# A change to a kernel

A Trainium2 kernel in raw Bass. Each change is traced through the code before it is run; then its result is given, and at the end why.

## The inputs

From the reference program:

~~~python
kernel_name = 'mk_seq_postln_d1_jaxref_r2_e5f0d8'
~~~

The reference program's inputs, by name, type and shape:

~~~text
L0_attn_x: float32 [2, 4096, 512]
L0_attn_h_filter: float32 [4, 512]
L0_attn_g_filter: float32 [4, 512]
L0_attn_h_synth: float32 [4, 512]
L0_attn_g_synth: float32 [4, 512]
L0_attn_norm_gamma: float32 [512]
L0_attn_norm_beta: float32 [512]
L0_ffn_w_gate: int32 [1536, 512]
L0_ffn_w_up: int32 [1536, 512]
L0_ffn_w_down: int32 [512, 1536]
~~~

## The kernel

This version passes the check below. Parts that the changes do not touch are left out, as marked.

~~~python
from contextlib import ExitStack
import concourse.bass as bass
from concourse import mybir
P = 128
BATCHES, SEQ, C = 2, 4096, 512
HID = 1536
NC = C // P
NH = HID // P
TOK = 1024
PER_BATCH = SEQ // TOK
ITERS = BATCHES * PER_BATCH
BLK = 512
SUBS = TOK // P
DSUB = BLK // P
M1 = TOK // 2
M2 = TOK // 4
XW = TOK + 6
LW = M1 + 2
QW = M2 + 3
HEAD = 32
LN_EPS = 1e-5
ATTN_EPS = 1e-6
X1_SCALE = 2048.0
H_SCALE = 0.125
WSCALE = 1.0 / 127.0
PIECES = 12
PW = HID
F32 = mybir.dt.float32
F16 = mybir.dt.float16
I32 = mybir.dt.int32
ALU = mybir.AluOpType
ACT = mybir.ActivationFunctionType
# ... lines 33 to 74 stand in the diff
        (THEN, "turn", 0), (THEN, "turn", 1), (THIS, "conv1", 3), (THIS, "out1", 3), (THEN, "turn", 2),
# ... lines 76 to 82 stand in the diff
                 [("synth1a", _c), ("synth1b", _c)]
FIRST_NORM = []
# ... lines 85 to 92 stand in the diff
              out):
    q_dram = nc.dram_tensor("q_scratch", [P, BATCHES, NC, SEQ // 4 + 3], F32, kind="Internal").ap()
    h2_dram = nc.dram_tensor("h2_scratch", [P, BATCHES, NC, SEQ // 4 + 3], F32, kind="Internal").ap()
    with ExitStack() as ctx:
        def sb(name, shape, dt=F32):
            return ctx.enter_context(nc.sbuf_tensor(name, shape, dt))
        def sem(name):
            return ctx.enter_context(nc.semaphore(name))
        w16 = sb("w16", [P, PIECES * PW], F16)
        coef = sb("coef", [P, NC, NCOEF])
        gamma_b = sb("gamma_b", [P, C])
        beta_b = sb("beta_b", [P, C])
        edge_sb = sb("edge_sb", [P, 2 * ITERS])
        ident = sb("ident", [P, P])
        mask = sb("mask", [P, P])
        zeros = sb("zeros", [P, 16])
        minus_half = sb("minus_half", [P, 1])
        eps1 = sb("eps1", [P, 1])
        xa = sb("xa", [P, NC, XW])
        l1 = sb("l1", [P, NC, LW])
        l2 = sb("l2", [P, NC, M2])
        h2 = sb("h2", [P, NC, M2])
        keys = sb("keys", [P, NC, M2])
        kv_sum = sb("kv_sum", [P, NC * P])
# ... lines 117 to 123 left out
        xb = sb("xb", [P, NC, XW])
# ... lines 125 to 127 left out
        h1 = h1_mem[:, :].rearrange("p (c n) -> p c n", c=NC)
# ... lines 129 to 132 left out
        s_chan = sb("s_chan", [P, NC, TOK])
        x1 = sb("x1", [P, SUBS, C])
        junk = sb("junk", [P, C], F16)
        st1 = sb("st1", [P, SUBS, 6])
        mv1 = sb("mv1", [P, SUBS, 2])
        rs1 = sb("rs1", [P, SUBS, 2])
        rs2 = sb("rs2", [P, SUBS, 6])
# ... lines 140 to 145 left out
        gate_s = sb("gate_s", [P, 2, BLK])
        h_f = sb("h_f", [P, 2, BLK])
        z = sb("z", [P, DSUB, C])
        rs3 = sb("rs3", [P, DSUB, 6])
        minus_part = sb("minus_part", [P, 1])
        ps_gu = [[ctx.enter_context(nc.psum_tensor(f"ps_{n}{k}", [P, BLK], F32)) for n in ("gate", "up")]
                 for k in range(2)]
        ps_d = [ctx.enter_context(nc.psum_tensor(f"ps_down{k}", [P, C], F32)) for k in range(2)]
        ps_x = ctx.enter_context(nc.psum_tensor("ps_x", [P, 512], F32))
        ps_y = ctx.enter_context(nc.psum_tensor("ps_y", [P, 512], F32))
        ld_const, zero_pads = sem("ld_const"), sem("zero_pads")
        ld_w = [sem(f"ld_w{n}") for n in range(3)]
        ld_xa = [sem(f"ld_xa{c}") for c in range(NC)]
        ld_xb, ld_q, ld_h2 = sem("ld_xb"), sem("ld_q"), sem("ld_h2")
        ld_xt = [sem(f"ld_xt{n}") for n in range(4)]
        st_q, st_h2 = sem("st_q"), sem("st_h2")
        st_out = [sem(f"st_out{t}") for t in range(DSUB)]
        set_dve, set_pool, coef_ready, w_cast = sem("set_dve"), sem("set_pool"), sem("coef_ready"), sem("w_cast")
        sums_zero = sem("sums_zero")
        l1_first, band2_first, low1_step, band2_step = (sem("l1_first"), sem("band2_first"), sem("low1_step"),
                                                        sem("band2_step"))
        exp_done, keys_step, turned, turn_out = sem("exp_done"), sem("keys_step"), sem("turned"), sem("turn_out")
        kv_ready, kv_added, blocks_step = sem("kv_ready"), sem("kv_added"), sem("blocks_step")
        diag_ready, conv1_ready, conv2_ready = sem("diag_ready"), sem("conv1_ready"), sem("conv2_ready")
# ... lines 170 to 176 stand in the diff
                                                           sem("var2"), sem("rstd2"), sem("shift2"))
        x1_ready, x1_turned, x1_hi_ready, x1_lo_ready = (sem("x1_ready"), sem("x1_turned"), sem("x1_hi_ready"),
                                                         sem("x1_lo_ready"))
        gu_ready, silu_done, h_mul, hi_done, lo_done = (sem("gu_ready"), sem("silu_done"), sem("h_mul"),
                                                        sem("hi_done"), sem("lo_done"))
        d_ready, z_done, nmean3, z_squares = sem("d_ready"), sem("z_done"), sem("nmean3"), sem("z_squares")
        var3, rstd3, shift3, out_done = sem("var3"), sem("rstd3"), sem("shift3"), sem("out_done")
        def hold(eng, semaphore, value):
            eng.wait_ge(semaphore, value)
            eng.nop(nofuse=True)
        def before(steps):
            def run(names, index, batch):
                for name, n in names:
                    if name in steps:
                        steps[name](index, batch, n)
            return run
        def diag(n):
            return z[:, n // 4, (n % 4) * P:(n % 4 + 1) * P]
        def before_analyses(eng, steps):
            def analysis(a, batch=0):
                for which, name, n in OPEN:
                    if name not in steps:
                        continue
                    if which is THIS:
                        steps[name](a, batch, n)
                    elif not first(a):
                        steps[name](a - 1, 0, n)
            analysis(0)
            analysis(1)
# ... lines 206 to 214 stand in the diff
            body(2, 0, True, True)
            body(3, 0, False, True)
            with eng.Fori(PER_BATCH, ITERS - 1) as i:
                body(i, 1, False, False)
            body(ITERS - 1, 1, False, True)
        def beside(b, k, i, batch, analysis, last, steps):
            for which, name, n in BESIDE.get((b, k), []):
                if name not in steps:
                    continue
                if which is NOW:
# ... lines 225 to 232 stand in the diff
            def load_xa(a, c):
                sp.dma_start(xa[:, c, :], x_chan[:, bass.ds(a, 1), c, :]).then_inc(ld_xa[c], 16)
            def low1(a, batch, p):
                if isinstance(a, int) and a == ITERS - 1:
                    return
                hold(sp, low1_step, (2 * a + p) * N_LOW1 + 6)
                load_xa(a + 1, 2 * p)
                load_xa(a + 1, 2 * p + 1)
            def keys_store(a, batch, _):
                at = (a - PER_BATCH * batch) * M2 + 1
                hold(sp, band2_step, (a + 1) * NC * N_BAND2)
                sp.dma_start(h2_dram[:, batch, :, bass.ds(at, M2)], h2[:, :, :]).then_inc(st_h2, 16)
                hold(sp, keys_step, (a + 1) * N_KEYS)
                sp.dma_start(q_dram[:, batch, :, bass.ds(at, M2)], keys[:, :, :]).then_inc(st_q, 16)
            def load_xb(j):
                sp.dma_start(xb[:, :, :], x_chan[:, bass.ds(j, 1), :, :].rearrange("p a c n -> p (a c) n")
                             ).then_inc(ld_xb, 16)
            def load_bands(j, batch):
                at = (j - PER_BATCH * batch) * M2
                hold(sp, st_q, 16 * PER_BATCH * (batch + 1))
                hold(sp, st_h2, 16 * PER_BATCH * (batch + 1))
                sp.dma_start(q_in[:, :, :], q_dram[:, batch, :, bass.ds(at, QW)]).then_inc(ld_q, 16)
                sp.dma_start(h2_in[:, :, :], h2_dram[:, batch, :, bass.ds(at, QW)]).then_inc(ld_h2, 16)
            def load_xt(j, t):
                sp.dma_start(xt[:, t % 4, :], x_tok[bass.ds(j * TOK + t * P, P), :]).then_inc(ld_xt[t % 4], 16)
            def after_norm2(j, batch, t):
                if isinstance(j, int) and j == ITERS - 1 and t >= 4:
                    return
                hold(sp, r_ready, SUBS * j + t + 1)
                load_xt(j + (t + 4) // SUBS, (t + 4) % SUBS)
            def load_weights(a, batch, _):
                if isinstance(a, int) and a == PER_BATCH:
                    return
                for n in range(3):
                    if not first(a):
                        hold(sp, w_cast, 3 * a)
                    sp.dma_start(stage[:, n * PW:(n + 1) * PW], weights[:, bass.ds((a * 3 + n) * PW, PW)]
                                 ).then_inc(ld_w[n], 16)
            def out1(a, batch, c):
                if c == 3:
                    low1(a, batch, 1)
            def first_bands(a, batch, _):
                if isinstance(a, int) and a == PER_BATCH - 1:
                    hold(sp, zero_pads, 64)
# ... lines 277 to 283 stand in the diff
            for dst, src in ((coef[:, :, 0:16], taps), (edge_sb[:, :], edge), (ident[:, :], identity),
                             (mask[:, :], block_mask), (head_of[:, :, :], head_mask),
                             (spread[:, :, :], head_spread), (gamma_b[:, :], gamma), (beta_b[:, :], beta)):
                sp.dma_start(dst, src).then_inc(ld_const, 16)
            hold(sp, set_dve, 1)
            for dram in (q_dram, h2_dram):
                for at, width in ((0, 1), (SEQ // 4 + 1, 2)):
                    sp.dma_start(dram[:, :, :, at:at + width], zeros[:, 0:8 * width].rearrange(
                        "p (b c w) -> p b c w", b=BATCHES, c=NC), allow_slow_non_contiguous=True
                        ).then_inc(zero_pads, 16)
            load_xb(0)
            before_analyses(sp, {**steps, "out1": out1, "weights": load_weights, "kv": first_bands})
            run(FIRST_NORM, 0, 0)
            def body(i, batch, analysis, last):
                more = not (last and batch == 1)
# ... lines 299 to 307 stand in the diff
                            B = 2 * i + b
                            hold(sp, out_done, DSUB * B + t + 1)
                            sp.dma_start(out[bass.ds(B * BLK + t * P, P), :], z[:, t, :]).then_inc(st_out[t], 16)
            iterations(sp, body)
            for t in range(DSUB):
                hold(sp, st_out[t], 16 * (2 * ITERS + 1))
        @block.tensor
# ... lines 315 to 329 stand in the diff
                    mm = pe.transpose(bank[:, n * P:(n + 1) * P], src, ident[:, :])
                mm.then_inc(turned, 1)
            def kv(a, batch, _):
                pe.wait_ge(turn_out, NC * (a + 1))
                for c in range(NC):
                    for n in range(2):
                        mm = pe.matmul(ps_x[:, c * P:(c + 1) * P], kvt[:, c, n * P:(n + 1) * P],
                                       kvt[:, c, (2 + n) * P:(3 + n) * P], start=(n == 0), stop=(n == 1))
                mm.then_inc(kv_ready, 1)
# ... lines 339 to 346 stand in the diff
                    mm = pe.matmul(ps_y[0:HEADS, 0:QW], z_heads[:, c, :], q_in[:, c, :], start=(c == 0),
                                   stop=(c == NC - 1))
                mm.then_inc(den_ready, 1)
# ... lines 350 to 357 stand in the diff
                    pe.wait_ge(att_done, NC * j + c)
                pe.matmul(ps_y[:, 0:QW], spread[:, c, :], den[:, :], start=True, stop=True)
                pe.matmul(ps_x[:, 0:QW], kv_blocks[:, c, :], q_in[:, c, :], start=True, stop=True
# ... lines 361 to 372 stand in the diff
            def norm3(j, batch, t):
                s = SUBS * j + t
                pe.wait_ge(x1_ready, s + 1)
                if t == 0:
# ... lines 377 to 384 stand in the diff
            steps = {"turn": turn, "kv": kv, "dens": dens, "attend": attend, "norm1": norm1, "norm3": norm3}
            def gate_up(B, b, k):
                if k == 0:
                    pe.wait_ge(x1_hi_ready, DSUB * (B + 1))
                    pe.wait_ge(x1_lo_ready, DSUB * (B + 1))
                pe.wait_ge(h_mul, NH * B + k + 1)
                for g in range(2):
                    for c in range(NC):
                        w = w16[:, (g * NC + c) * PW + k * P:(g * NC + c) * PW + (k + 1) * P]
                        pe.matmul(ps_gu[k % 2][g][:, :], w, x1_hi[:, b, c, :], start=(c == 0), stop=False)
                        mm = pe.matmul(ps_gu[k % 2][g][:, :], w, x1_lo[:, b, c, :], start=False, stop=(c == NC - 1))
                mm.then_inc(gu_ready, 1)
            def down(B, t):
                pe.wait_ge(z_done, DSUB * B + t + 1)
                for k in range(NH):
                    if t == 0 and k >= NH - 3:
                        pe.wait_ge(hi_done, NH * B + k + 1)
                        pe.wait_ge(lo_done, NH * B + k + 1)
                    elif t == 0 and k == 0:
                        pe.wait_ge(hi_done, NH * B + NH - 3)
                        pe.wait_ge(lo_done, NH * B + NH - 3)
                    w = w16[:, 2 * NC * PW + k * C:2 * NC * PW + (k + 1) * C]
                    pe.matmul(ps_d[t % 2][:, :], h_hi[:, k, t * P:(t + 1) * P], w, start=(k == 0), stop=False)
                    mm = pe.matmul(ps_d[t % 2][:, :], h_lo[:, k, t * P:(t + 1) * P], w, start=False,
                                   stop=(k == NH - 1))
                mm.then_inc(d_ready, 1)
            def body(i, batch, analysis, last):
                for b in range(2):
                    for k in range(NH):
                        gate_up(2 * i + b, b, k)
                        beside(b, k, i, batch, analysis, last, steps)
                    for t in range(DSUB):
                        beside(b, NH + t, i, batch, analysis, last, steps)
# ... lines 418 to 427 left out
            def conv2(a, batch, c):
                pe.wait_ge(low1_step, (2 * a + 2) * N_LOW1)
# ... lines 430 to 436 left out
            before_analyses(pe, {**steps, "conv1": conv1, "conv2": conv2})
            run = before(steps)
            run(FIRST_MIX + FIRST_NORM, 0, 0)
            pe.wait_ge(w_cast, PIECES)
            iterations(pe, body)
        @block.scalar
        def _(act):
            def first_tap(dst, src, c, tap, done):
                nc.scalar.activation(dst, src, ACT.Copy, scale=coef[:, c, tap:tap + 1]).then_inc(done, 1)
            def low1(a, batch, p):
                for c in (2 * p, 2 * p + 1):
                    act.wait_ge(ld_xa[c], 16 * (a + 1))
                    if c == 0 and not first(a):
                        act.wait_ge(band2_step, NC * N_BAND2 * a)
                    first_tap(l1[:, c, :], xa[:, c, 0:2 * LW - 1:2], c, H0, l1_first)
            def band2(a, batch, c):
                act.wait_ge(low1_step, (2 * a + c // 2 + 1) * N_LOW1)
                if c == 0 and not first(a):
                    act.wait_ge(keys_step, N_KEYS * a)
                    act.wait_ge(turned, NC * a)
                    act.wait_ge(st_h2, 16 * a)
                first_tap(l2[:, c, :], l1[:, c, 0:2 * M2 - 1:2], c, H0, band2_first)
                first_tap(h2[:, c, :], l1[:, c, 0:2 * M2 - 1:2], c, G0, band2_first)
            def exp(a, batch, _):
                act.wait_ge(band2_step, NC * N_BAND2 * (a + 1))
                nc.scalar.activation(keys[:, :, :], keys[:, :, :], ACT.Exp).then_inc(exp_done, 1)
# ... lines 463 to 470 stand in the diff
            def high1(j, batch, p):
# ... lines 472 to 481 stand in the diff
            def synth2(j, batch, c):
# ... lines 483 to 489 stand in the diff
            def attend(j, batch, c):
                act.wait_ge(qk_ready, NC * j + c + 1)
                if not (isinstance(j, int) and NC * j + c < 2):
                    act.wait_ge(syn2_step, N_SYN2 * (NC * j + c - 1))
                nc.scalar.activation(att[:, c % 2, :], ps_y[:, 0:QW], ACT.Copy).then_inc(rden_out, 1)
            def normq(j, batch, t):
                act.wait_ge(nmean2, SUBS * j + t + 1)
                nc.scalar.activation(junk[:, :], x1[:, t, :], ACT.Square, bias=rs2[:, t, 1:2],
                                     accum_out=rs2[:, t, 2:3]).then_inc(r_squares, 1)
            def normx(j, batch, t):
                act.wait_ge(shift2, SUBS * j + t + 1)
                act.wait_ge(r_squares, SUBS * j + t + 1)
                nc.scalar.activation(x1[:, t, :], x1[:, t, :], ACT.Identity, bias=rs2[:, t, 5:6],
                                     scale=rs2[:, t, 4:5]).then_inc(x1_ready, 1)
            def norm3(j, batch, t):
                act.wait_ge(x1_turned, SUBS * j + t + 1)
                nc.scalar.activation(x1_hi[:, t // DSUB, :, (t % DSUB) * P:(t % DSUB + 1) * P],
                                     ps_y[:, :].rearrange("p (c n) -> p c n", c=NC), ACT.Copy
                                     ).then_inc(x1_hi_ready, 1)
            early = {"low1": low1, "band2": band2, "high1": high1, "attend": attend, "synth2": synth2,
                     "norm3": norm3}
            late = {"exp": exp, "turn": turn, "normq": normq, "normx": normx}
            def out1(a, batch, c):
                half = LW // 2
                act.wait_ge(conv1_ready, 2 * a + c - 1)
                nc.scalar.activation(l1[:, c, 0:half], ps_gu[c - 2][0][:, 0:half], ACT.Copy)
                nc.scalar.activation(l1[:, c, half:LW], ps_gu[c - 2][1][:, 0:half], ACT.Copy
                                     ).then_inc(l1_first, 1)
            def out2(a, batch, c):
                act.wait_ge(conv2_ready, 2 * a + c - 1)
                for g, band in enumerate((l2, h2)):
                    nc.scalar.activation(band[:, c, :], ps_d[c - 2][:, g * M2:(g + 1) * M2], ACT.Copy
                                         ).then_inc(band2_first, 1)
            def cast_weights(a, batch, _):
                if isinstance(a, int) and a == PER_BATCH:
                    return
                for n in range(3):
                    act.wait_ge(ld_w[n], 16 * (a + 1))
                    nc.scalar.activation(w16[:, bass.ds((a * 3 + n) * PW, PW)], stage[:, n * PW:(n + 1) * PW],
                                         ACT.Copy).then_inc(w_cast, 1)
            act.wait_ge(coef_ready, 6)
            before_analyses(act, {**early, **late, "out1": out1, "out2": out2, "cast": cast_weights})
            run = before({**early, **late})
            run(FIRST_MIX + FIRST_NORM, 0, 0)
            def normalise(B, t):
                act.wait_ge(shift3, DSUB * B + t + 1)
                nc.scalar.activation(z[:, t, :], z[:, t, :], ACT.Identity, bias=rs3[:, t, 5:6],
                                     scale=rs3[:, t, 4:5]).then_inc(out_done, 1)
            def body(i, batch, analysis, last):
                for b in range(2):
                    B = 2 * i + b
                    for k in range(NH):
# ... lines 542 to 544 left out
                        beside(b, k, i, batch, analysis, last, early)
                        act.wait_ge(h_mul, NH * B + k + 3)
                        nc.scalar.activation(h_hi[:, k, :], h_f[:, k % 2, :], ACT.Copy).then_inc(hi_done, 1)
                        beside(b, k, i, batch, analysis, last, late)
                    for t in range(DSUB):
                        beside(b, NH + t, i, batch, analysis, last, early)
                        if t > 0:
                            normalise(B, t - 1)
                        beside(b, NH + t, i, batch, analysis, last, late)
# ... lines 554 to 559 left out
        def _(pool):
# ... lines 561 to 569 left out
            def norm1(j, batch, t):
                s = SUBS * j + t
# ... lines 572 to 580 left out
            def norm1_and_x(j, batch, t):
                xbeta(j, batch, t)
                norm1(j, batch, t)
            def norm2(j, batch, t):
                pool.wait_ge(r_ready, SUBS * j + t + 1)
                nc.gpsimd.tensor_tensor(rs2[:, t, 1:2], rs2[:, t, 0:1], minus_part[:, :], ALU.mult
                                        ).then_inc(nmean2, 1)
            def scale_and_shift(rs, n, squares, eps, shrink, var, rstd, shift):
                hold(pool, squares, n)
# ... lines 590 to 595 left out
            def normq(j, batch, t):
                scale_and_shift(rs2[:, t, :], SUBS * j + t + 1, r_squares, LN_EPS, X1_SCALE ** -2,
                                var2, rstd2, shift2)
            steps = {"norm1": norm1_and_x, "norm2": norm2, "normq": normq}
            before(steps)(FIRST_NORM, 0, 0)
            def body(i, batch, analysis, last):
                for b in range(2):
                    for k in range(NH + DSUB):
                        beside(b, k, i, batch, analysis, last, steps)
# ... lines 605 to 614 left out
        def _(dve):
# ... lines 616 to 620 left out
            for dst, a, b in ((S12, S0 + 1, S0 + 2), (S01, S0, S0 + 1), (S23, S0 + 2, S0 + 3),
                              (T12, T0 + 1, T0 + 2), (T01, T0, T0 + 1), (T23, T0 + 2, T0 + 3)):
# ... lines 623 to 627 left out
            def tap(acc, src, c, n, add=None):
                return V.scalar_tensor_tensor(out=acc, in0=src, scalar=coef[:, c, n:n + 1],
                                              in1=acc if add is None else add, op0=ALU.mult, op1=ALU.add)
# ... lines 631 to 633 left out
            def pair_taps(dst, src, p, g, j, first_done, step, base):
                for k in range(1, 4):
                    for u in range(2):
# ... lines 637 to 641 left out
                        tap(dst[:, c, :], src[:, c, k:k + 2 * LW - 1:2], c, g + k).then_inc(step, 1)
# ... lines 643 to 645 left out
            def low1(a, batch, p):
                pair_taps(l1, xa, p, H0, a, l1_first, low1_step, (2 * a + p) * N_LOW1)
            def band2(a, batch, c):
                n = (NC * a + c) * N_BAND2
                dve.wait_ge(low1_step, (2 * a + c // 2 + 1) * N_LOW1)
                dve.wait_ge(band2_first, 2 * (NC * a + c + 1))
                for k in range(1, 4):
                    for which, (band, g) in enumerate(((l2, H0), (h2, G0))):
                        if k > 1:
                            dve.wait_ge(band2_step, n + 2 * (k - 1) + which - 1)
                        tap(band[:, c, :], l1[:, c, k:k + 2 * M2 - 1:2], c, g + k).then_inc(band2_step, 1)
                dve.wait_ge(band2_step, n + 5)
                if c == 0 and not first(a):
                    dve.wait_ge(turned, NC * a)
                    dve.wait_ge(st_q, 16 * a)
                V.tensor_scalar(keys[:, c, :], l2[:, c, :], 0.0, None, ALU.min).then_inc(band2_step, 1)
            def keys_sum(a, batch, _):
                dve.wait_ge(exp_done, a + 1)
                for c in range(NC):
                    V.scalar_tensor_tensor(out=keys[:, c, :], in0=l2[:, c, :], scalar=0.0, in1=keys[:, c, :],
                                           op0=ALU.max, op1=ALU.add, accum_out=z_part[:, c:c + 1]
                                           ).then_inc(keys_step, 1)
                dve.wait_ge(keys_step, N_KEYS * a + NC)
                V.tensor_tensor(z_sum[:, :], z_sum[:, :], z_part[:, :], ALU.add).then_inc(keys_step, 1)
            def kv(a, batch, _):
                dve.wait_ge(kv_ready, a + 1)
                V.tensor_tensor(kv_sum[:, :], ps_x[:, :], kv_sum[:, :], ALU.add).then_inc(kv_added, 1)
            def blocks(a, batch, _):
                dve.wait_ge(kv_added, PER_BATCH * (batch + 1))
                V.tensor_tensor(kv_blocks[:, :, :], kv_sum[:, :].rearrange("p (c n) -> p c n", c=NC),
                                mask[:, None, :].to_broadcast([P, NC, P]), ALU.mult).then_inc(blocks_step, 1)
                dve.wait_ge(keys_step, N_KEYS * PER_BATCH * (batch + 1))
# ... lines 678 to 680 left out
            def high1(j, batch, p):
                pair_taps(h1, xb, p, G0, j, h1_first, high1_step, (2 * j + p) * N_HIGH1)
            def dens(j, batch, _):
# ... lines 684 to 687 left out
            def attend(j, batch, c):
                dve.wait_ge(rden_out, NC * j + c + 1)
                V.tensor_tensor(att[:, c % 2, :], ps_x[:, 0:QW], att[:, c % 2, :], ALU.mult).then_inc(att_done, 1)
            def synth2(j, batch, c):
                n = (NC * j + c) * N_SYN2
                u = M2 + 1
                a_, h_ = att[:, c % 2, :], h2_in[:, c, :]
                odd, even = low[:, c % 2, 0:2 * u - 1:2], low[:, c % 2, 1:2 * u:2]
                dve.wait_ge(low_first, 2 * (NC * j + c + 1))
                tap(even, h_[:, 1:1 + u], c, T12).then_inc(syn2_step, 1)
                tap(odd, h_[:, 1:1 + u], c, T23).then_inc(syn2_step, 1)
                dve.wait_ge(syn2_step, n + 1)
                tap(even, h_[:, 2:2 + u], c, T0 + 3).then_inc(syn2_step, 1)
                dve.wait_ge(att_done, NC * j + c + 1)
                dve.wait_ge(syn2_step, n + 2)
                tap(odd, a_[:, 0:u], c, S01).then_inc(syn2_step, 1)
                dve.wait_ge(syn2_step, n + 3)
                tap(even, a_[:, 0:u], c, S0).then_inc(syn2_step, 1)
                dve.wait_ge(syn2_step, n + 4)
                tap(odd, a_[:, 1:1 + u], c, S23).then_inc(syn2_step, 1)
                dve.wait_ge(syn2_step, n + 5)
                tap(even, a_[:, 1:1 + u], c, S12).then_inc(syn2_step, 1)
                dve.wait_ge(syn2_step, n + 7)
                tap(even, a_[:, 2:2 + u], c, S0 + 3).then_inc(syn2_step, 1)
# ... lines 712 to 745 stand in the diff
            def norm1(j, batch, t):
                s = SUBS * j + t
                dve.wait_ge(s_ready, s + 1)
                V.bn_stats(st1[:, t, :], ps_x[:, :]).then_inc(s_stats, 1)
                aggregate(mv1[:, t, :], st1[:, t, :], s_stats, s + 1).then_inc(s_mv, 1)
                dve.wait_ge(s_mv, s + 1)
                V.scalar_tensor_tensor(out=x1[:, t, :], in0=ps_x[:, :], scalar=mv1[:, t, 0:1],
                                       in1=gamma_b[:, :], op0=ALU.subtract, op1=ALU.mult).then_inc(s_centred, 1)
            def norm2(j, batch, t):
                s = SUBS * j + t
                dve.wait_ge(s_centred, s + 1)
                dve.wait_ge(x_beta, s + 1)
                dve.wait_ge(rstd1, s + 1)
                V.scalar_tensor_tensor(out=x1[:, t, :], in0=x1[:, t, :], scalar=rs1[:, t, 1:2],
                                       in1=xt[:, t % 4, :], op0=ALU.mult, op1=ALU.add,
                                       accum_out=rs2[:, t, 0:1]).then_inc(r_ready, 1)
            def norm3(j, batch, t):
                dve.wait_ge(x1_hi_ready, SUBS * j + t + 1)
                cols = slice((t % DSUB) * P, (t % DSUB + 1) * P)
                V.tensor_tensor(x1_lo[:, t // DSUB, :, cols], ps_y[:, :].rearrange("p (c n) -> p c n", c=NC),
                                x1_hi[:, t // DSUB, :, cols], ALU.subtract).then_inc(x1_lo_ready, 1)
            steps = {"low1": low1, "band2": band2, "keys": keys_sum, "kv": kv, "blocks": blocks, "high1": high1,
                     "dens": dens, "attend": attend, "synth2": synth2, "synth1a": synth1a, "synth1b": synth1b,
                     "norm1": norm1, "norm2": norm2, "norm3": norm3}
            def out1(a, batch, c):
                dve.wait_ge(l1_first, NC * a + c + 1)
                edges(l1[:, c, :], a).then_inc(low1_step, N_LOW1 // 2)
            def out2(a, batch, c):
                dve.wait_ge(band2_first, 2 * (NC * a + c + 1))
                V.tensor_scalar(keys[:, c, :], l2[:, c, :], 0.0, None, ALU.min).then_inc(band2_step, N_BAND2)
            def kv_add(a, batch, _):
                kv(a, batch, 0)
                if isinstance(a, int) and a == PER_BATCH - 1:
                    blocks(a, batch, 0)
                    dve.wait_ge(blocks_step, N_BLOCKS)
# ... lines 781 to 783 left out
            before_analyses(dve, {**{name: steps[name] for name in steps if name != "kv"}, "out1": out1,
                                  "out2": out2, "kv_add": kv_add})
            run = before(steps)
            run(FIRST_MIX + FIRST_NORM, 0, 0)
            def body(i, batch, analysis, last):
                for b in range(2):
                    B = 2 * i + b
                    for k in range(NH):
# ... lines 792 to 796 left out
                        beside(b, k, i, batch, analysis, last, steps)
# ... lines 798 to 800 left out
                    for t in range(DSUB):
                        n = DSUB * B + t
                        beside(b, NH + t, i, batch, analysis, last, steps)
# ... lines 804 to 810 left out
def kernel(L0_attn_x, L0_attn_h_filter, L0_attn_g_filter, L0_attn_h_synth, L0_attn_g_synth,
# ... lines 812 to 818 left out
    x_chan = np.stack([padded[:, j // PER_BATCH, :, j % PER_BATCH * TOK:j % PER_BATCH * TOK + XW]
# ... lines 820 to 830 left out
    edge[:, 0::PER_BATCH, 0] = 0.0
    edge[:, PER_BATCH - 1::PER_BATCH, 1] = 0.0
# ... lines 833 to 849 left out
~~~

## The check

Each version is built for the chip and then run in the instruction-level simulator with its race detector on. The run must end, and the outputs must be finite and agree with the reference within bounds. A version can fail by a data race, a semaphore race, a deadlock, NaN or inf, wrong values, a read of memory that it has not written, or a refusal by the build. The simulator fills memory that was never written with NaN and refuses most reads of bytes that still belong to an earlier tile. The race detector takes semaphore waits and drains, with what follows from them, as order. Queue order serves between TensorE's matmuls and transposes, except in the row-tile case below; on another engine it does not order a compute instruction's write after an earlier compute instruction's read, whatever the distance. It also counts as data races, when nothing orders them, two engines on one PSUM bank and 32-partition quadrant, reads included; two matmuls from different row tiles of one tiling mode into one bank and quadrant; and two Pool instructions in which different Q7 cores both read or both write the same 16 partitions, the cores being counted from each operand's start partition. A wait on an engine's compute instruction covers its earlier compute instructions. Most reads of SBUF or PSUM bytes last written under another tensor's name are refused, padding included.

## Change 1, to the kernel above

~~~diff
--- before.py
+++ after.py
@@ -33,42 +33,40 @@
 H0, G0, S0, T0 = 0, 4, 8, 12
 S12, S01, S23, T12, T01, T23 = 16, 17, 18, 19, 20, 21
 NCOEF = 22
-NEXT, NOW, ANA = "next iteration", "this iteration", "analysis"
+NEXT, NOW, ANA, LATE = "next iteration", "this iteration", "analysis", "close of the former analysis"
 BESIDE = {
-    (0, 0): [(NOW, "norm2", 4), (NOW, "normq", 4), (NOW, "norm1", 6)],
-    (0, 1): [(NOW, "normx", 4), (NOW, "norm2", 5), (NOW, "normq", 5), (NOW, "norm1", 7),
-             (ANA, "low1", 0)],
-    (0, 2): [(NOW, "norm3", 4), (NOW, "normx", 5), (NOW, "norm2", 6), (NOW, "normq", 6)],
-    (0, 3): [(NOW, "norm3", 5), (NOW, "normx", 6), (NOW, "norm2", 7), (NOW, "normq", 7),
-             (ANA, "low1", 1)],
-    (0, 4): [(NOW, "norm3", 6), (NOW, "normx", 7), (NEXT, "high1", 0)],
-    (0, 5): [(NOW, "norm3", 7)],
-    (0, 6): [(NEXT, "dens", 0)],
-    (0, 7): [(NEXT, "high1", 1)],
-    (0, 8): [(NEXT, "attend", 0), (NEXT, "synth2", 0)],
-    (0, 9): [(NEXT, "synth1a", 0)],
-    (0, 11): [(NEXT, "synth1b", 0)],
-    (0, 12): [(NEXT, "attend", 1), (NEXT, "synth2", 1)],
-    (0, 13): [(NEXT, "synth1a", 1)],
-    (0, 14): [(NEXT, "synth1b", 1)],
-    (0, 15): [(NEXT, "attend", 2), (NEXT, "synth2", 2)],
-    (1, 0): [(NEXT, "synth1a", 2)],
-    (1, 1): [(NEXT, "synth1b", 2)],
-    (1, 2): [(NEXT, "attend", 3), (NEXT, "synth2", 3)],
-    (1, 3): [(NEXT, "synth1a", 3)],
-    (1, 5): [(NEXT, "synth1b", 3), (ANA, "band2", 0)],
-    (1, 6): [(ANA, "band2", 1)],
-    (1, 7): [(NEXT, "norm1", 0), (ANA, "band2", 2)],
-    (1, 8): [(NEXT, "norm2", 0), (NEXT, "normq", 0), (NEXT, "norm1", 1), (ANA, "band2", 3), (ANA, "exp", 0)],
-    (1, 9): [(NEXT, "normx", 0), (NEXT, "norm2", 1), (NEXT, "normq", 1), (NEXT, "norm1", 2)],
-    (1, 10): [(NEXT, "norm3", 0), (NEXT, "normx", 1), (NEXT, "norm2", 2), (NEXT, "normq", 2),
-              (NEXT, "norm1", 3), (ANA, "keys", 0)],
-    (1, 11): [(NEXT, "norm3", 1), (NEXT, "normx", 2), (NEXT, "norm2", 3), (NEXT, "normq", 3)],
-    (1, 12): [(NEXT, "norm3", 2), (NEXT, "normx", 3), (ANA, "turn", 0), (ANA, "turn", 1), (ANA, "turn", 2),
-              (ANA, "turn", 3)],
-    (1, 13): [(ANA, "kv", 0), (NEXT, "norm3", 3), (ANA, "blocks", 0)],
-    (1, 14): [(NEXT, "norm1", 4)],
-    (1, 15): [(NEXT, "norm1", 5)],
+    (0, 0): [(NOW, "norm1", 4), (LATE, "keys", 0)],
+    (0, 1): [(NOW, "norm2", 4), (NOW, "normq", 4), (NOW, "norm1", 5)],
+    (0, 2): [(NOW, "normx", 4), (NOW, "norm2", 5), (NOW, "normq", 5), (ANA, "low1", 0)],
+    (0, 3): [(NOW, "norm3", 4), (NOW, "normx", 5), (NOW, "norm1", 6)],
+    (0, 4): [(NOW, "norm3", 5), (NOW, "norm2", 6), (NOW, "normq", 6), (NOW, "norm1", 7)],
+    (0, 5): [(NOW, "normx", 6), (NOW, "norm2", 7), (NOW, "normq", 7), (ANA, "low1", 1)],
+    (0, 6): [(NOW, "norm3", 6), (NOW, "normx", 7), (NEXT, "bands", 0)],
+    (0, 7): [(NOW, "norm3", 7), (LATE, "turn", 0)],
+    (0, 8): [(LATE, "turn", 1), (LATE, "turn", 2)],
+    (0, 9): [(LATE, "turn", 3), (LATE, "kv", 0), (LATE, "blocks", 0), (NEXT, "high1", 0)],
+    (0, 10): [(NEXT, "dens", 0)],
+    (0, 11): [(NEXT, "high1", 1)],
+    (0, 12): [(NEXT, "attend", 0), (NEXT, "synth1a", 0)],
+    (0, 13): [(NEXT, "synth2", 0), (NEXT, "synth1a", 1)],
+    (0, 14): [(NEXT, "attend", 1), (NEXT, "synth1a", 2)],
+    (0, 15): [(NEXT, "synth2", 1), (NEXT, "synth1a", 3)],
+    (1, 0): [(NEXT, "synth1b", 0)],
+    (1, 1): [(NEXT, "attend", 2)],
+    (1, 2): [(NEXT, "synth2", 2)],
+    (1, 3): [(NEXT, "synth1b", 1)],
+    (1, 4): [(NEXT, "attend", 3)],
+    (1, 5): [(NEXT, "synth2", 3)],
+    (1, 6): [(NEXT, "synth1b", 2)],
+    (1, 8): [(NEXT, "synth1b", 3)],
+    (1, 9): [(NEXT, "norm1", 0)],
+    (1, 10): [(NEXT, "norm2", 0), (NEXT, "normq", 0), (NEXT, "norm1", 1)],
+    (1, 11): [(NEXT, "normx", 0), (NEXT, "norm2", 1), (NEXT, "normq", 1), (NEXT, "norm1", 2)],
+    (1, 12): [(NEXT, "norm3", 0), (NEXT, "normx", 1), (NEXT, "norm2", 2), (NEXT, "normq", 2),
+              (NEXT, "norm1", 3), (ANA, "band2", 0)],
+    (1, 13): [(NEXT, "norm3", 1), (NEXT, "normx", 2), (NEXT, "norm2", 3), (NEXT, "normq", 3), (ANA, "band2", 1)],
+    (1, 14): [(NEXT, "norm3", 2), (NEXT, "normx", 3), (ANA, "band2", 2)],
+    (1, 15): [(NEXT, "norm3", 3), (ANA, "band2", 3), (ANA, "exp", 0)],
 }
 THEN, THIS = "former analysis", "this analysis"
 OPEN = [(THEN, "keys", 0), (THIS, "low1", 0), (THIS, "weights", 0), (THIS, "conv1", 2), (THIS, "out1", 2),
@@ -76,7 +74,6 @@
         (THEN, "turn", 3), (THIS, "band2", 0), (THIS, "band2", 1), (THIS, "conv2", 2), (THIS, "cast", 0),
         (THEN, "kv", 0), (THIS, "conv2", 3), (THEN, "kv_add", 0), (THIS, "out2", 2), (THIS, "out2", 3),
         (THIS, "exp", 0)]
-CLOSE = [(name, n) for which, name, n in OPEN if which is THEN]
 FIRST_MIX = [("high1", 0), ("dens", 0), ("high1", 1), ("attend", 0)]
 for _c in range(NC):
     FIRST_MIX += [("synth2", _c)] + ([("attend", _c + 1)] if _c + 1 < NC else []) + \
@@ -85,8 +82,8 @@
 for _s in range(7):
     FIRST_NORM += ([("norm3", _s - 3)] if 0 <= _s - 3 < 4 else []) + ([("normx", _s - 2)] if 0 <= _s - 2 < 4 else []) + \
                   ([("norm2", _s - 1), ("normq", _s - 1)] if 0 <= _s - 1 < 4 else []) + \
-                  ([("norm1", _s)] if _s < 6 else [])
-N_HIGH1, N_LOW1, N_BAND2, N_SYN2, N_SYN1, N_KEYS, N_BLOCKS = 8, 8, 7, 9, 10, 5, 5
+                  ([("norm1", _s)] if _s < 4 else [])
+N_HIGH1, N_LOW1, N_BAND2, N_SYN2, N_SYN1A, N_SYN1B, N_KEYS, N_BLOCKS = 8, 8, 7, 9, 5, 5, 5, 5
 AHEAD = PER_BATCH + 1
 HEADS = C // HEAD
 def mixer_ffn(nc, x_tok, x_chan, taps, gamma, beta, edge, weights, identity, block_mask, head_mask, head_spread,
@@ -170,7 +167,7 @@
         h1_first, low_first, high1_step = sem("h1_first"), sem("low_first"), sem("high1_step")
         den_ready, den_step, qk_ready, rden_out, att_done = (sem("den_ready"), sem("den_step"), sem("qk_ready"),
                                                              sem("rden_out"), sem("att_done"))
-        syn2_step, syn1_step = sem("syn2_step"), sem("syn1_step")
+        syn2_step, syn1a_step, syn1b_step = sem("syn2_step"), sem("syn1a_step"), sem("syn1b_step")
         s_ready, s_stats, s_mv, s_centred = sem("s_ready"), sem("s_stats"), sem("s_mv"), sem("s_centred")
         var1_eps, rstd1, x_beta = sem("var1_eps"), sem("rstd1"), sem("x_beta")
         r_ready, nmean2, r_squares, var2, rstd2, shift2 = (sem("r_ready"), sem("nmean2"), sem("r_squares"),
@@ -206,9 +203,10 @@
             with eng.Fori(2, PER_BATCH) as a:
                 analysis(a)
             analysis(PER_BATCH, 1)
-            before(steps)(CLOSE, PER_BATCH, 1)
         def first(index):
             return isinstance(index, int) and index == 0
+        def closed_before(j, batch):
+            return batch == 0 or (isinstance(j, int) and j == PER_BATCH)
         def iterations(eng, body):
             with eng.Fori(0, 2) as i:
                 body(i, 0, True, False)
@@ -225,8 +223,10 @@
                     steps[name](i, batch, n)
                 elif which is NEXT and not (last and batch == 1):
                     steps[name](i + 1, batch + (1 if last and not analysis else 0), n)
-                elif which is ANA and analysis and (name != "blocks" or last):
+                elif which is ANA and analysis:
                     steps[name](i + AHEAD, 1, n)
+                elif which is LATE and batch == 0 and (name != "blocks" or not analysis):
+                    steps[name](i + PER_BATCH, 1, n)
         block = ctx.enter_context(nc.Block())
         @block.sync
         def _(sp):
@@ -277,7 +277,10 @@
                     load_bands(0, 0)
                     for t in range(4):
                         load_xt(0, t)
-            steps = {"low1": low1, "keys": keys_store, "norm2": after_norm2}
+            def next_bands(j, batch, _):
+                hold(sp, syn2_step, N_SYN2 * NC * j)
+                load_bands(j, batch)
+            steps = {"low1": low1, "keys": keys_store, "norm2": after_norm2, "bands": next_bands}
             run = before(steps)
             for c in range(NC):
                 load_xa(0, c)
@@ -299,9 +302,8 @@
                 for b in range(2):
                     for k in range(NH + DSUB):
                         if (b, k) == (0, 0) and more:
-                            hold(sp, syn1_step, N_SYN1 * NC * (i + 1))
+                            hold(sp, syn1a_step, N_SYN1A * NC * (i + 1))
                             load_xb(i + 1)
-                            load_bands(i + 1, batch + (1 if last and not analysis else 0))
                         beside(b, k, i, batch, analysis, last, steps)
                         if k >= NH:
                             t = k - NH
@@ -315,15 +317,14 @@
         def _(pe):
             def turn(a, batch, c):
                 bank = (ps_x, ps_y)[c % 2]
-                beside_mix = batch == 1 and not (isinstance(a, int) and a == PER_BATCH)
                 if c == 0:
                     pe.wait_ge(keys_step, (a + 1) * N_KEYS - 1)
-                    if not first(a):
+                    if batch == 1:
+                        pe.wait_ge(s_centred, SUBS * (a - PER_BATCH + 1))
+                    elif not first(a):
                         pe.wait_ge(kv_added, a)
-                    if beside_mix:
-                        pe.wait_ge(s_centred, SUBS * (a - PER_BATCH) + 4)
-                if c == 1 and beside_mix:
-                    pe.wait_ge(x1_lo_ready, SUBS * (a - PER_BATCH) + 3)
+                if c == 1 and batch == 1:
+                    pe.wait_ge(x1_lo_ready, SUBS * (a - PER_BATCH + 1))
                 if c >= 2:
                     pe.wait_ge(turn_out, NC * a + c - 1)
                 for n, src in enumerate((keys[:, c, 0:P], keys[:, c, P:2 * P], l2[:, c, 0:P], l2[:, c, P:2 * P])):
@@ -339,8 +340,8 @@
             def dens(j, batch, _):
                 pe.wait_ge(ld_q, 16 * (j + 1))
                 pe.wait_ge(blocks_step, N_BLOCKS * (batch + 1))
-                if first(j):
-                    pe.wait_ge(turn_out, NC * AHEAD)
+                if closed_before(j, batch):
+                    pe.wait_ge(turn_out, NC * (j + PER_BATCH))
                 else:
                     pe.wait_ge(x1_lo_ready, SUBS * j)
                 for c in range(NC):
@@ -350,8 +351,8 @@
             def attend(j, batch, c):
                 if c == 0:
                     pe.wait_ge(den_step, 2 * (j + 1))
-                    if first(j):
-                        pe.wait_ge(kv_added, AHEAD)
+                    if closed_before(j, batch):
+                        pe.wait_ge(kv_added, j + PER_BATCH)
                     else:
                         pe.wait_ge(s_centred, SUBS * j)
                 else:
@@ -361,12 +362,10 @@
                           ).then_inc(qk_ready, 1)
             def norm1(j, batch, t):
                 if t == 0:
-                    pe.wait_ge(syn1_step, N_SYN1 * NC * (j + 1))
+                    pe.wait_ge(syn1b_step, N_SYN1B * NC * (j + 1))
                     pe.wait_ge(att_done, NC * (j + 1))
                 else:
                     pe.wait_ge(s_centred, SUBS * j + t)
-                if t == 4 and batch == 0:
-                    pe.wait_ge(kv_added, j + AHEAD)
                 for c in range(NC):
                     mm = pe.transpose(ps_x[:, c * P:(c + 1) * P], s_chan[:, c, t * P:(t + 1) * P], ident[:, :])
                 mm.then_inc(s_ready, 1)
@@ -377,8 +376,6 @@
                     pe.wait_ge(att_done, NC * (j + 1))
                 else:
                     pe.wait_ge(x1_lo_ready, s)
-                if t == 3 and batch == 0:
-                    pe.wait_ge(turn_out, NC * (j + AHEAD))
                 for c in range(NC):
                     mm = pe.transpose(ps_y[:, c * P:(c + 1) * P], x1[:, t, c * P:(c + 1) * P], ident[:, :])
                 mm.then_inc(x1_turned, 1)
@@ -463,8 +460,8 @@
             def turn(a, batch, c):
                 act.wait_ge(turned, NC * a + c + 1)
                 if c == 0:
-                    if batch == 1 and not (isinstance(a, int) and a == PER_BATCH):
-                        act.wait_ge(syn1_step, N_SYN1 * NC * (a - PER_BATCH + 1))
+                    if batch == 1:
+                        act.wait_ge(syn1a_step, N_SYN1A * NC * (a - PER_BATCH + 1))
                     if not first(a):
                         act.wait_ge(kv_ready, a)
                 nc.scalar.activation(kvt[:, c, :], (ps_x, ps_y)[c % 2][:, :], ACT.Copy).then_inc(turn_out, 1)
@@ -472,10 +469,8 @@
                 if p == 0:
                     act.wait_ge(ld_xb, 16 * (j + 1))
                     if not first(j):
-                        act.wait_ge(syn1_step, N_SYN1 * NC * j)
-                    if first(j):
-                        act.wait_ge(kv_ready, AHEAD)
-                    elif batch == 0 or isinstance(j, int):
+                        act.wait_ge(syn1a_step, N_SYN1A * NC * j)
+                    if closed_before(j, batch):
                         act.wait_ge(kv_ready, j + PER_BATCH)
                 for c in (2 * p, 2 * p + 1):
                     first_tap(h1[:, c, :], xb[:, c, 0:2 * LW - 1:2], c, G0, h1_first)
@@ -483,7 +478,7 @@
                 if c == 0:
                     act.wait_ge(ld_h2, 16 * (j + 1))
                 if not (isinstance(j, int) and NC * j + c < 2):
-                    act.wait_ge(syn1_step, N_SYN1 * (NC * j + c - 1))
+                    act.wait_ge(syn1b_step, N_SYN1B * (NC * j + c - 1))
                 u = M2 + 1
                 first_tap(low[:, c % 2, 0:2 * u - 1:2], h2_in[:, c, 0:u], c, T01, low_first)
                 first_tap(low[:, c % 2, 1:2 * u:2], h2_in[:, c, 0:u], c, T0, low_first)
@@ -712,34 +707,34 @@
                 dve.wait_ge(syn2_step, n + 8)
                 edges(low[:, c % 2, :], j).then_inc(syn2_step, 1)
             def synth1a(j, batch, c):
-                n = (NC * j + c) * N_SYN1
+                n = (NC * j + c) * N_SYN1A
                 even, odd = s_chan[:, c, 0:TOK - 1:2], s_chan[:, c, 1:TOK:2]
                 dve.wait_ge(high1_step, (2 * j + c // 2 + 1) * N_HIGH1)
                 if c == 0 and not first(j):
                     dve.wait_ge(s_ready, SUBS * j)
-                tap(even, h1[:, c, 0:M1], c, T0, xb[:, c, 3:3 + TOK - 1:2]).then_inc(syn1_step, 1)
-                tap(odd, h1[:, c, 1:1 + M1], c, T01, xb[:, c, 4:4 + TOK - 1:2]).then_inc(syn1_step, 1)
-                dve.wait_ge(syn1_step, n + 1)
-                tap(even, h1[:, c, 1:1 + M1], c, T12).then_inc(syn1_step, 1)
-                dve.wait_ge(syn1_step, n + 2)
-                tap(odd, h1[:, c, 2:2 + M1], c, T23).then_inc(syn1_step, 1)
-                dve.wait_ge(syn1_step, n + 3)
-                tap(even, h1[:, c, 2:2 + M1], c, T0 + 3).then_inc(syn1_step, 1)
+                tap(even, h1[:, c, 0:M1], c, T0, xb[:, c, 3:3 + TOK - 1:2]).then_inc(syn1a_step, 1)
+                tap(odd, h1[:, c, 1:1 + M1], c, T01, xb[:, c, 4:4 + TOK - 1:2]).then_inc(syn1a_step, 1)
+                dve.wait_ge(syn1a_step, n + 1)
+                tap(even, h1[:, c, 1:1 + M1], c, T12).then_inc(syn1a_step, 1)
+                dve.wait_ge(syn1a_step, n + 2)
+                tap(odd, h1[:, c, 2:2 + M1], c, T23).then_inc(syn1a_step, 1)
+                dve.wait_ge(syn1a_step, n + 3)
+                tap(even, h1[:, c, 2:2 + M1], c, T0 + 3).then_inc(syn1a_step, 1)
             def synth1b(j, batch, c):
-                n = (NC * j + c) * N_SYN1
+                n = (NC * j + c) * N_SYN1B
                 even, odd = s_chan[:, c, 0:TOK - 1:2], s_chan[:, c, 1:TOK:2]
                 lw = low[:, c % 2, :]
                 dve.wait_ge(syn2_step, (NC * j + c + 1) * N_SYN2)
-                dve.wait_ge(syn1_step, n + 4)
-                tap(odd, lw[:, 1:1 + M1], c, S01).then_inc(syn1_step, 1)
-                dve.wait_ge(syn1_step, n + 5)
-                tap(even, lw[:, 0:M1], c, S0).then_inc(syn1_step, 1)
-                dve.wait_ge(syn1_step, n + 6)
-                tap(odd, lw[:, 2:2 + M1], c, S23).then_inc(syn1_step, 1)
-                dve.wait_ge(syn1_step, n + 7)
-                tap(even, lw[:, 1:1 + M1], c, S12).then_inc(syn1_step, 1)
-                dve.wait_ge(syn1_step, n + 9)
-                tap(even, lw[:, 2:2 + M1], c, S0 + 3).then_inc(syn1_step, 1)
+                dve.wait_ge(syn1a_step, (NC * j + c) * N_SYN1A + 4)
+                tap(odd, lw[:, 1:1 + M1], c, S01).then_inc(syn1b_step, 1)
+                dve.wait_ge(syn1a_step, (NC * j + c + 1) * N_SYN1A)
+                tap(even, lw[:, 0:M1], c, S0).then_inc(syn1b_step, 1)
+                dve.wait_ge(syn1b_step, n + 1)
+                tap(odd, lw[:, 2:2 + M1], c, S23).then_inc(syn1b_step, 1)
+                dve.wait_ge(syn1b_step, n + 2)
+                tap(even, lw[:, 1:1 + M1], c, S12).then_inc(syn1b_step, 1)
+                dve.wait_ge(syn1b_step, n + 4)
+                tap(even, lw[:, 2:2 + M1], c, S0 + 3).then_inc(syn1b_step, 1)
             def aggregate(dst, src, stats, value):
                 hold(dve, stats, value)
                 return V.bn_aggr(dst, src)
~~~

### Trace

1. The diff, hunk by hunk.
 - BESIDE is redrawn and a LATE tag is added. The close of analysis i+4 (keys, turn, kv, blocks) moves into body i. synth1a and synth1b separate, and "bands" is new.
 - CLOSE is removed, and FIRST_NORM stops norm1 at 3.
 - N_SYN1 becomes N_SYN1A and N_SYN1B, 5 each, and syn1_step becomes syn1a_step and syn1b_step.
 - before_analyses drops its closing run, and closed_before is added.
 - beside gains a LATE arm for batch 0.
 - Sync: next_bands is added, and the xb wait moves to syn1a_step.
 - TensorE: the ps_x/ps_y waits of turn, dens, attend, norm1 and norm3 change.
 - ScalarE: the waits of turn, high1 and synth2 change.
 - VectorE: synth1a and synth1b count on two semaphores.

2. Indices of the LATE work. Bodies 0..3 have batch 0, so LATE gives a = 4..7. ANA gives a = i+5 for i = 0..2, that is 5, 6, 7. Analysis 4 runs up to exp in `analysis(PER_BATCH, 1)`, and its keys come at body 0 (0,0). "blocks" needs `not analysis`, which is body 3 only, after kv for a=7. No analysis is skipped or doubled.

3. Do the split synth1 counts order each accumulation? synth1a gives even 1, odd 2, even 3, odd 4, even 5.
 - In synth1b the first odd tap waits for syn1a base+4, and the first even tap for base+5.
 - Odd S23 waits n+1, even S12 waits n+2, and the last even tap waits n+4, its predecessor.
 - norm1 waits `N_SYN1B * NC * (j + 1)`, so s_chan is complete when it is transposed.
 
 synth1a(j+1) overwrites s_chan after `s_ready, SUBS * j` in its own index, which covers transpose 7 of the previous iteration.

4. low has two slots. ScalarE synth2(c) waits for `N_SYN1B * (NC * j + c - 1)`, meaning synth1b(c-2). The order is synth2 0 (0,13), synth2 1 (0,15), synth1b 0 (1,0), synth2 2 (1,2), synth1b 1 (1,3), synth2 3 (1,5). Each producer stands before its waiter. The att slots follow the same pattern through syn2_step.

5. Band loads. next_bands(j) holds syn2_step 36j, the end of synth2 for j-1, whose chain includes the matmuls on q_in. For body 3 the batch is 1 and st_q must reach 128. Store 7 is issued by the sync queue at (0,0), while bands stands at (0,6), so that hold can be met.

6. Banks ps_x and ps_y in body 0, a=4. turn 0 waits s_centred 8 and keys_step 24; turn 1 waits x1_lo_ready 8. These cover norm1 7 and norm3 7. dens(1) waits turn_out 20 and attend(1,0) waits kv_added 5, so the reads of turn and kv finish before those banks are rewritten.

7. Can turn, kv and high1 make progress at (0,9)? The entry is `(0, 9): [(LATE, "turn", 3), (LATE, "kv", 0), (LATE, "blocks", 0), (NEXT, "high1", 0)]`. On ScalarE this list is not walked once in order. The body calls `beside(..., early)`, then waits h_mul and copies h_hi, then calls `beside(..., late)`. high1 is in `early`; turn is in `late`. ScalarE therefore issues high1 0 before turn 3.

8. The waits of that high1, for body i=0: j=1, batch = 0 + 0. `ld_xb` 32 is met by the load at (0,0). syn1a_step 20 was reached in FIRST_MIX. Then `if closed_before(j, batch): act.wait_ge(kv_ready, j + PER_BATCH)`. batch is 0, so closed_before is true and the value is 5. kv_ready counts one per analysis; a = 0..3 have given 4. The fifth can only come from kv(4), at TensorE's (0,9).

9. What does kv(4) need? `pe.wait_ge(turn_out, NC * (a + 1))` is 20. ScalarE's increments of turn_out are 16 from analyses 0..3, then turn 0 at (0,7) late and turns 1 and 2 at (0,8) late: 19. The twentieth is turn 3, in the late part of (0,9), behind high1's wait on the same in-order queue. Does TensorE reach this point? turn 3 there waits turn_out 4·4+2 = 18, which holds, so it transposes and then stops in kv at 20.

10. The cycle is ScalarE high1(1,0) waits kv_ready 5, TensorE kv(4) waits turn_out 20, and turn_out 20 needs ScalarE turn(4,3), queued behind high1. No other printed line increments kv_ready or turn_out. Before the change high1 0 stood at (0,4), turns at (1,12) and kv at (1,13); the closing run issued turn before the first mix, so no early item shared a slot with the turn it needed. Here the opposite order is fixed by the code.

11. Is the stop avoided by ScalarE pulling turn 3 ahead? The Trainium skill states that this engine's queue is strict FIFO, so it cannot be.

12. Remaining places. In (1,12) and (1,13) Pool now runs normq where the z normalisation also runs; Pool's and VectorE's own lines there are left out, so their relative order is not judged. These slots come after (0,9) of body 0 anyway. x1[:, t] is rewritten by the next iteration in later slots than before. l2 is held until `turned, NC * a` and `keys_step, N_KEYS * a` in ScalarE's band2, and keys until `turned, NC * a` and `st_q, 16 * a` in VectorE's band2. kvt against h1 seems to rest on syn1a_step and kv_ready; the declaration lines of kvt and h1_mem are left out.

13. Weighing. Steps 3 to 6 show the first mix and the early slots of body 0 ordered, with no race visible in the printed lines. The cycle of steps 7 to 10 is certain on every schedule and is met in the first body. The forecast is a deadlock at slot (0,9) of iteration 0, with ScalarE on kv_ready 5 and TensorE on turn_out 20.

Verdict before the run: it deadlocks (chance of passing: 2 in 100).

### Result

The version deadlocked.

~~~text
DeadlockException: Deadlock detected!
simulate(): machine quiescent with 41 timeline(s) still parked — deadlock:
  core 0 I-1533: parked on SemWait { wait: SyncWait { sync_type: semaphore, id: 134, ant_name: Some("turn_out"), wait_mode: sem_ge_reg, wait_value: None, wait_reg: Some("PE_tmp_1530") }, receive_overhead_ns: 29 }
  core 0 I-376: parked on SemWait { wait: SyncWait { sync_type: semaphore, id: 181, ant_name: Some("out_done"), wait_mode: sem_ge_reg, wait_value: None, wait_reg: Some("SP_tmp_373") }, receive_overhead_ns: 0 }
  core 0 I-5642: parked on SemWait { wait: SyncWait { sync_type: semaphore, id: 135, ant_name: Some("kv_ready"), wait_mode: sem_ge_reg, wait_value: None, wait_reg: Some("Activation_tmp_5527") }, receive_overhead_ns: 8 }
[cut]
~~~

## Trying a fix

Steps 7 to 10 found this cycle: Activation's `kv_ready` wait is high1's for 5, and the `turn_out` wait fits TensorE's for 20; `out_done` is sync downstream. The message is cut. A repair can put high1 behind the late turn 3, and slot (0,10) serves.

~~~diff
--- before.py
+++ after.py
@@ -45,6 +45,6 @@
     (0, 7): [(NOW, "norm3", 7), (LATE, "turn", 0)],
     (0, 8): [(LATE, "turn", 1), (LATE, "turn", 2)],
-    (0, 9): [(LATE, "turn", 3), (LATE, "kv", 0), (LATE, "blocks", 0), (NEXT, "high1", 0)],
-    (0, 10): [(NEXT, "dens", 0)],
+    (0, 9): [(LATE, "turn", 3), (LATE, "kv", 0), (LATE, "blocks", 0)],
+    (0, 10): [(NEXT, "high1", 0), (NEXT, "dens", 0)],
     (0, 11): [(NEXT, "high1", 1)],
     (0, 12): [(NEXT, "attend", 0), (NEXT, "synth1a", 0)],
~~~

ScalarE now issues turn 3 in (0,9) late, TensorE's kv gets `turn_out` 20, and high1 in (0,10) finds `kv_ready` 5. Both high1 halves still precede their synth1a, and no count or buffer size changes. The risk is a second fault hidden behind the first: normq now meets the z normalisation in (1,12) and (1,13), where Pool's lines are left out, and left-out aliases may race. The printed waits elsewhere close, so a pass is favoured. Chance of passing: 82 in 100.

The patched version passed the check.

The run confirms that putting high1 in (0, 10), behind turn 3 and kv in (0, 9), ends the deadlock; the patched version was not run on a chip. This cures the fault: ScalarE can issue turn 3 before it waits for kv. It gives up one slot of distance between high1 0 and high1 1. The forecast's risk in (1, 12) and (1, 13) rested on left-out lines and did not show.

## Why change 1 failed

The rule that decides is from the code: a slot's `early` steps run before its `late` ones on ScalarE, whatever the table's order. The Trainium skill ("TensorE: Matmul & The Clock Gate") adds that ScalarE's queue is strict FIFO. In the kernel before the change, high1 0 stood at (0, 4), and the turns it needed had been issued in an earlier body or in the closing run. A chip would hang too (not run).

The trace in hindsight. The forecast before the first run was right. Steps 7 to 10 decided it, and the result settles that cycle; its parked waits fit step 13.

Step 12 rested on left-out lines for Pool's and VectorE's order and for kvt against h1. The failing run does not settle these. The patched version shares those lines and passed, so the check found no fault there.

To carry over. When a table of interleaved steps is redrawn, expand each slot per engine in the order that engine's body really issues it, early and late groups included. Then check that no wait needs, directly or through other engines, an increment that the same in-order engine issues later, in that slot or in a later one.
